# A change to a kernel

A Trainium2 kernel in Tile for eight cores. Each change is traced through the code before it is run; then its result is given, and at the end why.

## The inputs

From the reference program:

~~~python
kernel_name = 'mk_adj_preln_d2_adj_r2_1492f6'
_drawn_inputs = setup_float32
def setup_float32(seed: int=0):
    np.random.seed(seed)
    _w = jnp.asarray
    def _rec_inputs():
        import jax
        import jax.numpy as jnp
        _gk = jax.random.key(0)
        x = -0.0005207 + 1.001 * jax.random.normal(jax.random.fold_in(_gk, 1), (8192, 128), jnp.float32)
        _a = jax.random.bernoulli(jax.random.fold_in(_gk, 2), 0.000244141, (8192, 8192))
        _a = jnp.logical_or(_a, jnp.swapaxes(_a, -1, -2))
        _a = jnp.logical_or(_a, jnp.eye(8192, dtype=bool))
        _af = _a.astype(jnp.float32)
        adj = _af
        return (x, adj)
    x, adj = _rec_inputs()
    def _L0_gnn_setup():
        import jax, jax.numpy as jnp
        import numpy as np
        NEG_INF = -9000000000000000.0
        ALPHA = 0.2
        key = jax.random.key(0)
        ks = jax.random.split(key, 8)
        N, F = (4096, 128)
        h = jax.random.normal(ks[0], (N, F), dtype=jnp.float32)
        adj = jax.random.randint(ks[1], (N, N), 0, 2).astype(jnp.float32)
        W = jax.random.normal(ks[2], (F, F), dtype=jnp.float32) * 0.05
        a = jax.random.normal(ks[3], (2 * F, 1), dtype=jnp.float32) * 0.05
        w_ih = jax.random.normal(ks[4], (3 * F, F), dtype=jnp.float32) * 0.05
        w_hh = jax.random.normal(ks[5], (3 * F, F), dtype=jnp.float32) * 0.05
        b_ih = jax.random.normal(ks[6], (3 * F,), dtype=jnp.float32) * 0.05
        b_hh = jax.random.normal(ks[7], (3 * F,), dtype=jnp.float32) * 0.05
        return {'h': h, 'adj': adj, 'W': W, 'a': a, 'w_ih': w_ih, 'w_hh': w_hh, 'b_ih': b_ih, 'b_hh': b_hh}
    _L0_gnn_all = _L0_gnn_setup()
    _L0_gnn_in = {k: v for k, v in _L0_gnn_all.items() if k in ('W', 'a', 'w_ih', 'w_hh', 'b_ih', 'b_hh')}
    del _L0_gnn_all
    def _L1_gnn_setup():
        import jax, jax.numpy as jnp
        import numpy as np
        N_NODES = 8192
        D_FEAT = 128
        key = jax.random.key(0)
        k1, k2, k3 = jax.random.split(key, 3)
        x = jax.random.normal(k1, (N_NODES, D_FEAT), dtype=jnp.float32)
        adj_matrix = jax.random.uniform(k2, (N_NODES, N_NODES), dtype=jnp.float32) / N_NODES
        W = jax.random.normal(k3, (D_FEAT, D_FEAT), dtype=jnp.float32) / np.sqrt(D_FEAT)
        b = jnp.zeros((D_FEAT,), dtype=jnp.float32)
        return {'x': x, 'adj_matrix': adj_matrix, 'W': W, 'b': b}
    _L1_gnn_all = _L1_gnn_setup()
    _L1_gnn_in = {k: v for k, v in _L1_gnn_all.items() if k in ('W', 'b')}
    del _L1_gnn_all
    return {'x': x, 'adj': adj, 'L0_gnn_W': _L0_gnn_in['W'], 'L0_gnn_a': _L0_gnn_in['a'], 'L0_gnn_w_ih': _L0_gnn_in['w_ih'], 'L0_gnn_w_hh': _L0_gnn_in['w_hh'], 'L0_gnn_b_ih': _L0_gnn_in['b_ih'], 'L0_gnn_b_hh': _L0_gnn_in['b_hh'], 'L1_gnn_W': _L1_gnn_in['W'], 'L1_gnn_b': _L1_gnn_in['b']}
def setup_float32(seed=0):
    import zlib
    import numpy as np
    out = dict(_drawn_inputs(seed))
    spreads = {'L1_gnn_b': (0.0, 0.1)}
    factors = {'L0_gnn_a': 8.0, 'L0_gnn_b_hh': 4.693}
    for name, (base, spread) in spreads.items():
        noise = np.random.default_rng([zlib.crc32(name.encode()), seed]).standard_normal(out[name].shape)
        drawn = base * np.exp(spread * noise) if base else spread * noise
        out[name] = jnp.asarray(drawn.astype(out[name].dtype))
    for name, factor in factors.items():
        out[name] = (out[name] * factor).astype(out[name].dtype)
    return out
def setup_inputs():
    return {k: jnp.asarray(v).astype(jnp.bfloat16) for k, v in setup_float32(0).items()}
~~~

## The kernel

This version passes the check below.

~~~python
from concourse import mybir
import concourse.bass as bass
NC_ALL = ("core_a", "core_b", "hbm")
GROUPS = [list(range(8))]
A = mybir.AluOpType
F = mybir.ActivationFunctionType
BF = mybir.dt.bfloat16
F32 = mybir.dt.float32
I32 = mybir.dt.int32
ET = mybir.EngineType
AG = "R p f -> S p R f"
PW = 132
LIM = 36.0
LEAD = 4
def input_shard_spec():
    return {"x": (NC_ALL, None), "adj": (NC_ALL, None)}
def kernel(tc, ins, outs):
    with tc.manual_schedule(engines={ET.PE, ET.Activation, ET.DVE, ET.Pool, ET.SP}):
        body(tc, ins, outs)
def body(tc, ins, outs):
    nc = tc.nc
    out = outs[0]
    V, S, P, G = nc.vector, nc.scalar, nc.tensor, nc.gpsimd
    adj = ins["adj"].rearrange("(h p t) c -> h p t c", h=2, p=128, t=4)
    with tc.sbuf_pool(name="cst", bufs=1) as cst, \
            tc.sbuf_pool(name="stg", bufs=3) as stg, \
            tc.sbuf_pool(name="wrk", bufs=1) as wrk, \
            tc.sbuf_pool(name="xp", bufs=4) as xp, \
            tc.sbuf_pool(name="mp", bufs=2) as mp, \
            tc.sbuf_pool(name="tp", bufs=1) as tpool, \
            tc.psum_pool(name="pt", bufs=2) as ppt, \
            tc.psum_pool(name="pa", bufs=2) as ppa, \
            tc.psum_pool(name="pm", bufs=2) as ppm:
        def misc(name):
            return ppm.tile([128, 512], F32, name=name, tag="misc")
        def bank(name):
            return ppa.tile([128, 512], F32, name=name, tag="scr")
        order = [(hj, R) for hj in range(2) for R in range(8)]
        chs, pTs, Ts, Xs = {}, {}, {}, {}
        def load(n):
            h, (hj, R) = n // 16, order[n % 16]
            if n < 6:
                ch = tpool.tile([128, 4, 512], BF, name=f"ch{n}", tag=f"T{16 + n}")
            else:
                ch = stg.tile([128, 4, 512], BF, name="ch")
            chs[n] = ch
            if n == 4:
                V.memset(ch[:, 0, 0:2], 0.0)
            c0 = R * 1024 + hj * 512
            nc.sync.dma_start(out=ch[:], in_=adj[h][:, :, c0:c0 + 512])
        def trans(n, tjs=(0, 1, 2, 3)):
            if n not in pTs:
                pTs[n] = ppt.tile([128, 4, 512], BF, name="pT")
            pT = pTs[n]
            for tj in tjs:
                for t in range(4):
                    P.transpose(pT[:, tj, t * 128:(t + 1) * 128], chs[n][:, t, tj:tj + 509:4], ident[:])
        def evac(n, sl=slice(0, 4), eng="act"):
            key = (n // 16, order[n % 16])
            if key not in Ts:
                Ts[key] = tpool.tile([128, 4, 512], BF, name=f"T{n}", tag=f"T{n}")
            if eng == "act":
                S.activation(Ts[key][:, sl, :], pTs[n][:, sl, :], F.Copy)
            else:
                V.tensor_scalar(out=Ts[key][:, sl, :].bitcast(I32), in0=pTs[n][:, sl, :].bitcast(I32), scalar1=0, scalar2=None, op0=A.bitwise_or)
        def front(n):
            if n < 32:
                trans(n)
                evac(n)
                if 9 <= n + 3 < 32:
                    load(n + 3)
        Ms = {}
        WHOLE = (15, 31)
        def mask(n):
            T = Ts[n // 16, order[n % 16]]
            M = tpool.tile([128, 4, 512], BF, name=f"M{n}", tag=f"T{24 + n}") if n < 6 else mp.tile([128, 4, 512], BF, name="M")
            V.tensor_scalar(out=M[:], in0=T[:], scalar1=0.0, scalar2=None, op0=A.is_gt)
            Ms[n] = M
        def weigh(n):
            h, (hj, R) = n // 16, order[n % 16]
            X = xp.tile([128, 4, 512], BF, name="X")
            Xs[n] = X
            if n not in Ms:
                mask(n)
            M = Ms[n]
            for tj in (2, 3, 0, 1):
                c = R * 4 + tj
                V.tensor_scalar(out=X[:, tj, :], in0=rho[:, h, :], scalar1=rall[:, hj, c:c + 1], scalar2=1.0, op0=A.mult, op1=A.max)
                if tj == 3 and n not in WHOLE:
                    G.tensor_tensor(out=X[:, 2:4, :], in0=X[:, 2:4, :], in1=M[:, 2:4, :], op=A.mult)
            if n + 1 < 32 and n + 1 not in Ms:
                mask(n + 1)
            w = 4 if n in WHOLE else 2
            V.tensor_tensor(out=X[:, 0:w, :], in0=X[:, 0:w, :], in1=M[:, 0:w, :], op=A.mult)
        accs = {}
        def mm(n, tjs):
            if not 0 <= n < 32:
                return
            h, (hj, R) = n // 16, order[n % 16]
            for tj in tjs:
                for t in range(4):
                    P.matmul(accs[h][t // 2][:, (t % 2) * PW:(t % 2) * PW + 129],
                             lhsT=Xs[n][:, tj, t * 128:(t + 1) * 128],
                             rhs=whv[:, hj, R, tj, 0:129],
                             start=(n % 16 == 0 and tj == 0 and t % 2 == 0), stop=(n % 16 == 15 and tj == 3),
                             skip_group_check=True)
        xt = cst.tile([128, 2, 4, 128], BF, name="xt")
        xv = ins["x"].rearrange("(h p t) d -> h p t d", h=2, p=128, t=4)
        nc.sync.dma_start(out=xt[:, 0], in_=xv[0])
        wnat0 = cst.tile([128, 128], BF, name="wnat0")
        wnat = tpool.tile([128, 8, 128], BF, name="wnat", tag="T30")
        nc.scalar.dma_start(out=wnat0[:], in_=ins["L0_gnn_W"][:, :])
        avec = cst.tile([128, 2], BF, name="avec")
        nc.scalar.dma_start(out=avec[:], in_=ins["L0_gnn_a"].rearrange("(k f) o -> f (k o)", k=2))
        nc.sync.dma_start(out=xt[:, 1], in_=xv[1])
        for n in range(4):
            load(n)
        idf = cst.tile([128, 128], F32, name="idf")
        V.memset(idf[:], 0.0)
        G.affine_select(out=idf[:], in_=idf[:], pattern=[[-1, 128]], compare_op=A.not_equal, fill=1.0, base=0, channel_multiplier=1)
        nhalf = cst.tile([128, 8], F32, name="nhalf")
        V.memset(nhalf[:], -0.5)
        ones2 = cst.tile([2, 128], BF, name="ones2")
        V.memset(ones2[:], 1.0)
        bias = cst.tile([2, 512], BF, name="bias")
        V.memset(bias[:], 0.0)
        pays = [cst.tile([128, 4, PW], BF, name=f"pay{hj}") for hj in range(2)]
        for p in pays:
            V.memset(p[:, :, 129], 0.0)
        ident = cst.tile([128, 128], BF, name="ident")
        V.tensor_copy(ident[:], idf[:])
        b1row = cst.tile([1, 128], BF, name="b1row")
        wh = cst.tile([128, 2, 8, 4 * PW], BF, name="wh")
        whv = wh[:].rearrange("p h r (k f) -> p h r k f", f=PW)
        def stats(src, ntile, pre):
            st = wrk.tile([128, ntile, 6], F32, name=pre + "st")
            for k in range(ntile):
                V.bn_stats(out=st[:, k, :], in_=src(k))
            return stats_b(st, ntile, pre)
        def stats_a(h):
            st = wrk.tile([128, 4, 6], F32, name=f"a{h}st")
            for k in range(4):
                V.bn_stats(out=st[:, k, :], in_=xt[:, h, k, :])
            return st, 4, f"a{h}"
        def stats_b(st, ntile, pre):
            mv = wrk.tile([128, ntile, 2], F32, name=pre + "mv")
            rs = wrk.tile([128, ntile], F32, name=pre + "rs")
            for k in range(ntile):
                V.bn_aggr(out=mv[:, k, :], in_=st[:, k, :])
            V.tensor_scalar(out=rs[:], in0=mv[:, :, 1], scalar1=1e-5, scalar2=None, op0=A.add)
            G.tensor_tensor(out=rs[:], in0=rs[:], in1=nhalf[:, 0:ntile], op=A.pow)
            return mv, rs
        xf = xt[:].rearrange("p h t d -> p (h t) d")
        hn = cst.tile([128, 8, 128], BF, name="hn")
        hT = cst.tile([128, 8, 128], BF, name="hT")
        wT = cst.tile([128, 8, 128], BF, name="wT")
        wmat = cst.tile([128, 130], BF, name="wmat")
        wsb = cst.tile([128, 128], BF, name="wsb")
        rho = cst.tile([128, 2, 512], BF, name="rho")
        rall = cst.tile([128, 2, 32], F32, name="rall")
        dl = cst.tile([128, 2, 4], F32, name="dl")
        def norm(h, mv, rs, ts=(0, 1, 2, 3)):
            for t in ts:
                V.tensor_scalar(out=hn[:, 4 * h + t, :], in0=xf[:, 4 * h + t, :], scalar1=mv[:, t, 0:1], scalar2=rs[:, t:t + 1], op0=A.subtract, op1=A.mult)
        def flip(h):
            flip_pe(h)
            flip_dve(h)
        pxs = {}
        def flip_dve(h):
            V.tensor_scalar(out=hT[:, 4 * h:4 * h + 4, :], in0=pxs[h], scalar1=0.0, scalar2=None, op0=A.max)
        def flip_pe(h):
            px = misc("px")
            pv = px[:, 0:256].bitcast(BF).rearrange("p (k i) -> p k i", k=4)
            for t in range(4):
                P.transpose(pv[:, t, :], hn[:, 4 * h + t, :], ident[:])
            pxs[h] = pv
        def project(hj, mid=lambda: None):
            pay = pays[hj]
            pwh = [bank("pwh") for _ in range(2)]
            for t in range(4):
                P.matmul(pwh[t // 2][:, (t % 2) * 130:(t % 2) * 130 + 130], lhsT=hT[:, 4 * hj + t, :], rhs=wmat[:], start=t % 2 == 0, stop=True, skip_group_check=True)
            mid()
            vs = [w[:, 0:260].rearrange("p (k f) -> p k f", f=130) for w in pwh]
            pv = pay[:].rearrange("p (b k) f -> p b k f", b=2)
            dv = dl[:, hj, :].rearrange("p (b k) -> p b k", b=2)
            for b in range(2):
                V.tensor_scalar(out=dv[:, b, :], in0=vs[b][:, :, 129], scalar1=-LIM, scalar2=LIM, op0=A.max, op1=A.min)
            S.activation(dl[:, hj, :], dl[:, hj, :], F.Exp, scale=0.2)
            for b in range(2):
                V.tensor_copy(pv[:, b, :, 130], vs[b][:, :, 129])
            for b in range(2):
                V.tensor_tensor(out=pv[:, b, :, 131], in0=vs[b][:, :, 129], in1=pv[:, b, :, 130], op=A.subtract)
            V.tensor_copy(pay[:, :, 128], dl[:, hj, :])
            for b in range(2):
                V.tensor_tensor(out=pv[:, b, :, 0:128], in0=vs[b][:, :, 0:128], in1=dv[:, b, :].unsqueeze(2).to_broadcast([128, 2, 128]), op=A.mult)
        def rows(h):
            pr = misc("pr")
            P.matmul(pr[:], lhsT=wsb[:], rhs=hT[:, 4 * h:4 * h + 4, :], start=True, stop=True)
            S.activation(rho[:, h, :], pr[:], F.Exp, scale=0.8)
        def bound(h):
            V.tensor_scalar(out=rho[:, h, :], in0=rho[:, h, :], scalar1=3.2e12, scalar2=None, op0=A.min)
        def cols(hj):
            whc = wh[:, hj].rearrange("p r (k f) -> p (r k) f", f=PW)
            V.tensor_tensor(out=rall[:, hj, :], in0=whc[:, :, 130], in1=whc[:, :, 131], op=A.add)
            V.tensor_scalar(out=rall[:, hj, :], in0=rall[:, hj, :], scalar1=-LIM, scalar2=LIM, op0=A.max, op1=A.min)
            S.activation(rall[:, hj, :], rall[:, hj, :], F.Exp, scale=0.8)
        warm = misc("warm")
        for _ in range(36):
            P.matmul(warm[:, 0:128], lhsT=ident[:], rhs=ident[:], start=True, stop=True)
        def send(cc, hj):
            inc = cc.remote_dma_broadcast_einops(wh[:, hj], pays[hj][:].rearrange("p k f -> p (k f)"), remote_sem=cc.sems[hj], repeat=AG)
            cc.wait_inc(cc.sems[hj], inc, acquire=[wh[:, hj]])
        with tc.collective(replica_groups=GROUPS, shared_outs=[wh[:, 0], wh[:, 1]], sems=2) as cc:
            pw = misc("pw")
            pwv = pw[:].bitcast(BF).rearrange("p (k i) -> p k i", k=8)
            P.transpose(pwv[:, 0, :], wnat0[:], ident[:])
            S.copy(wT[:, 0, :], pwv[:, 0, :])
            stt0 = stats_a(0)
            mv0, rs0 = stats_b(*stt0)
            V.tensor_copy(wmat[:, 0:128], wnat0[:])
            pwa = misc("pwa")
            P.matmul(pwa[:, 0:2], lhsT=wT[:, 0, :], rhs=avec[:], start=True, stop=True)
            S.copy(wmat[:, 128:130], pwa[:, 0:2])
            S.copy(wsb[:], pwa[:, 0:1].to_broadcast([128, 128]))
            stt1 = stats_a(1)
            norm(0, mv0, rs0)
            lo, hi = slice(0, 2), slice(2, 4)
            flip_pe(0)
            trans(0, (0, 1))
            evac(0, lo)
            mv1, rs1 = stats_b(*stt1)
            flip_dve(0)
            project(0, lambda: norm(1, mv1, rs1, (0, 1)))
            send(cc, 0)
            rows(0)
            trans(0, (2, 3))
            for n in range(4, 9):
                load(n)
            bound(0)
            norm(1, mv1, rs1, (2, 3))
            evac(0, hi, "dve")
            flip_pe(1)
            flip_dve(1)
            trans(1, (0, 1))
            evac(1, lo)
            project(1)
            send(cc, 1)
        trans(1, (2, 3))
        evac(1, hi)
        mask(0)
        cols(0)
        trans(2)
        evac(2)
        front(3)
        b_ih = ins["L0_gnn_b_ih"].rearrange("(o n) -> o n", o=1)
        b_hh = ins["L0_gnn_b_hh"].rearrange("(o n) -> o n", o=1)
        w1T = wT[:, 1, :]
        wihT = wT[:, 2:5, :].rearrange("p g e -> p (g e)")
        whhT = wT[:, 5:8, :].rearrange("p g e -> p (g e)")
        b1b = cst.tile([128, 128], F32, name="b1b")
        def late_loads():
            nc.sync.dma_start(out=wnat[:, 1, :], in_=ins["L1_gnn_W"][:, :])
            nc.sync.dma_start(out=wnat[:, 2:5, :], in_=ins["L0_gnn_w_ih"].rearrange("(g e) f -> e g f", g=3))
            nc.sync.dma_start(out=wnat[:, 5:8, :], in_=ins["L0_gnn_w_hh"].rearrange("(g e) f -> e g f", g=3))
            nc.sync.dma_start(out=bias[0:1, 0:384], in_=b_ih)
            nc.sync.dma_start(out=bias[1:2, 0:256], in_=b_hh[:, 0:256])
            nc.sync.dma_start(out=bias[1:2, 384:512], in_=b_hh[:, 256:384])
            nc.sync.dma_start(out=b1row[:], in_=ins["L1_gnn_b"].rearrange("(o n) -> o n", o=1))
        def late_weights():
            pw = misc("pw2")
            pwv = pw[:].bitcast(BF).rearrange("p (k i) -> p k i", k=8)
            for k in range(1, 8):
                P.transpose(pwv[:, k, :], wnat[:, k, :], ident[:])
            S.copy(wT[:, 1:8, :], pwv[:, 1:8, :])
            pb1 = misc("pb1")
            P.matmul(pb1[:, 0:128], lhsT=ones2[0:1, :], rhs=b1row[:], start=True, stop=True)
            S.copy(b1b[:], pb1[:, 0:128])
        h2all = {}
        st8 = {}
        def t_norm(h):
            acc = accs[h]
            rden = wrk.tile([128, 2, 2], F32, name="rden")
            hp = wrk.tile([128, 4, 128], BF, name="hp")
            for b in range(2):
                av = acc[b][:, 0:2 * PW].rearrange("p (t f) -> p t f", f=PW)
                V.reciprocal(rden[:, b, :], av[:, :, 128])
                V.tensor_tensor(out=hp[:, 2 * b:2 * b + 2, :], in0=av[:, :, 0:128], in1=rden[:, b, :].unsqueeze(2).to_broadcast([128, 2, 128]), op=A.mult)
            st8["hp"] = hp
            st8["hpT"] = wrk.tile([128, 4, 128], BF, name="hpT")
            st8["gT"] = wrk.tile([128, 4, 128], BF, name="gT")
            for b in range(2):
                st8["rz", b] = wrk.tile([128, 2, 256], BF, name=f"rz{b}")
                st8["q", b] = wrk.tile([128, 2, 128], F32, name=f"q{b}")
                st8["n", b] = wrk.tile([128, 2, 128], BF, name=f"n{b}")
                st8["g", b] = wrk.tile([128, 2, 128], BF, name=f"g{b}")
                st8["h2", b] = wrk.tile([128, 2, 128], BF, name=f"h2_{b}")
        def t_hpT(h, b):
            if ("php", h) not in st8:
                php = bank("php")
                st8["php", h] = php[:, 0:256].bitcast(BF).rearrange("p (k i) -> p k i", k=4)
            phv = st8["php", h]
            for t in (2 * b, 2 * b + 1):
                P.transpose(phv[:, t, :], st8["hp"][:, t, :], ident[:])
            S.copy(st8["hpT"][:, 2 * b:2 * b + 2, :], phv[:, 2 * b:2 * b + 2, :])
        def t_gates_pre(h, o, k):
            P.matmul(o, lhsT=ones2[:], rhs=bias[:], start=True, stop=False, skip_group_check=True)
            P.matmul(o[:, 0:256], lhsT=hT[:, 4 * h + k, :], rhs=whhT[:, 0:256], start=False, stop=False, skip_group_check=True)
            P.matmul(o[:, 384:512], lhsT=hT[:, 4 * h + k, :], rhs=whhT[:, 256:384], start=False, stop=False, skip_group_check=True)
        def t_gates(o, k):
            P.matmul(o[:, 0:384], lhsT=st8["hpT"][:, k, :], rhs=wihT, start=False, stop=True, skip_group_check=True)
        def t_sig(pg, b, sl):
            S.activation(st8["rz", b][:, sl, :], pg[:, :, 0:256], F.Sigmoid)
        def t_q(pg, b, sl):
            q = st8["q", b]
            V.tensor_tensor(out=q[:, sl, :], in0=st8["rz", b][:, sl, 0:128], in1=pg[:, :, 384:512], op=A.mult)
            V.tensor_tensor(out=q[:, sl, :], in0=q[:, sl, :], in1=pg[:, :, 256:384], op=A.add)
        def t_tanh(b):
            S.activation(st8["n", b][:], st8["q", b][:], F.Tanh)
        def t_w(h, b, E=V):
            k0 = 4 * h + 2 * b
            e, xs = st8["g", b], xf[:, k0:k0 + 2, :]
            E.tensor_tensor(out=e[:], in0=st8["rz", b][:, :, 128:256], in1=hn[:, k0:k0 + 2, :], op=A.mult)
            E.tensor_tensor(out=xs, in0=xs, in1=e[:], op=A.add)
        def t_x1(h, b):
            k0 = 4 * h + 2 * b
            e, xs = st8["g", b], xf[:, k0:k0 + 2, :]
            V.scalar_tensor_tensor(out=e[:], in0=st8["rz", b][:, :, 128:256], scalar=1.0, in1=st8["n", b][:], op0=A.subtract, op1=A.mult)
            V.tensor_tensor(out=xs, in0=xs, in1=e[:], op=A.subtract)
            mv, st8["rs", b] = stats(lambda i: xs[:, i, :], 2, f"b{b}")
            for i in range(2):
                V.tensor_scalar(out=e[:, i, :], in0=xs[:, i, :], scalar1=mv[:, i, 0:1], scalar2=None, op0=A.subtract)
        def t_gT(h, b):
            if ("pgt", h) not in st8:
                pgt = bank("pgt")
                st8["pgt", h] = pgt[:, 0:256].bitcast(BF).rearrange("p (k i) -> p k i", k=4)
            pgv = st8["pgt", h]
            for i in range(2):
                P.transpose(pgv[:, 2 * b + i, :], st8["g", b][:, i, :], ident[:])
            S.activation(st8["gT"][:, 2 * b:2 * b + 2, :], pgv[:, 2 * b:2 * b + 2, :], F.Relu)
        def t_h2_pe(h, b, ph2=None):
            if ph2 is None:
                ph2 = bank("ph2")
            st8["ph2", b] = ph2
            for i in range(2):
                P.matmul(ph2[:, i * 128:(i + 1) * 128], lhsT=st8["gT"][:, 2 * b + i, :], rhs=w1T, start=True, stop=True)
        def t_h2_out(h, b, cc):
            h2, ph2 = st8["h2", b], st8["ph2", b]
            for i in range(2):
                V.scalar_tensor_tensor(out=h2[:, i, :], in0=ph2[:, i * 128:(i + 1) * 128], scalar=st8["rs", b][:, i:i + 1], in1=b1b[:], op0=A.mult, op1=A.add)
            inc = cc.remote_dma_broadcast_einops(h2all[h, b][:], h2[:].rearrange("p t f -> p (t f)"), remote_sem=cc.sems[b], repeat=AG)
            cc.wait_inc(cc.sems[b], inc, acquire=[h2all[h, b][:]])
        def spread_tail():
            one = slice(0, 1), slice(1, 2)
            pg = {}
            def gates(b):
                for i in range(2):
                    pg[b, i] = bank("pg")[:].rearrange("p (o f) -> p o f", o=1)
                    t_gates_pre(0, pg[b, i][:, 0, :], 2 * b + i)
                    t_gates(pg[b, i][:, 0, :], 2 * b + i)
                    t_sig(pg[b, i], b, one[i])
            t_norm(0)
            yield
            t_hpT(0, 0)
            t_hpT(0, 1)
            yield
            yield
            gates(0)
            yield
            for i in range(2):
                t_q(pg[0, i], 0, one[i])
            yield
            t_tanh(0)
            gates(1)
            yield
            t_w(0, 0)
            t_x1(0, 0)
            for i in range(2):
                t_q(pg[1, i], 1, one[i])
            yield
            t_gT(0, 0)
            t_tanh(1)
            yield
            t_w(0, 1)
            t_x1(0, 1)
            yield
            for b in range(2):
                h2all[0, b] = stg.tile([128, 8, 256], BF, name=f"ha0{b}", tag="ch")
            with tc.collective(replica_groups=GROUPS, shared_outs=[h2all[0, 0][:], h2all[0, 1][:]], sems=2) as cc:
                t_h2_pe(0, 0)
                t_gT(0, 1)
                yield
                t_h2_out(0, 0, cc)
                yield
                t_h2_pe(0, 1)
                yield
                t_h2_out(0, 1, cc)
            yield
        def last_pre(pg):
            pg[0] = ppt.tile([128, 2, 512], F32, name="pg0", tag="pT")
            pg1 = ppt.tile([128, 2, 512], F32, name="pg1", tag="pT")
            pg[1] = [pg1[:, i, :] for i in range(2)]
            for i in range(2):
                t_gates_pre(1, pg[0][:, i, :], i)
            for i in range(2):
                t_gates_pre(1, pg[1][i], 2 + i)
        def last_tail(pg, cc):
            t_norm(1)
            scr = [misc(f"scr{i}") for i in range(2)]
            st8["php", 1] = scr[0][:, 0:256].bitcast(BF).rearrange("p (k i) -> p k i", k=4)
            st8["pgt", 1] = scr[0][:, 256:512].bitcast(BF).rearrange("p (k i) -> p k i", k=4)
            some_l1(1)
            t_hpT(1, 0)
            t_hpT(1, 1)
            some_l1(1)
            for i in range(2):
                t_gates(pg[0][:, i, :], i)
            t_sig(pg[0], 0, slice(0, 2))
            t_w(1, 0, G)
            for i in range(2):
                t_gates(pg[1][i], 2 + i)
                t_sig(pg[1][i].rearrange("p (o f) -> p o f", o=1), 1, slice(i, i + 1))
            t_w(1, 1, G)
            some_l1(7)
            t_q(pg[0], 0, slice(0, 2))
            t_tanh(0)
            for i in range(2):
                t_q(pg[1][i].rearrange("p (o f) -> p o f", o=1), 1, slice(i, i + 1))
            t_tanh(1)
            t_x1(1, 0)
            t_gT(1, 0)
            t_x1(1, 1)
            some_l1(2)
            t_h2_pe(1, 0, scr[1][:, 0:256])
            t_h2_out(1, 0, cc)
            some_l1(1)
            t_gT(1, 1)
            some_l1(1)
            t_h2_pe(1, 1, scr[1][:, 256:512])
            t_h2_out(1, 1, cc)
        L1 = {}
        def l1(p, ih, R, ts=(0, 1, 2, 3)):
            hj, b = p
            for i in range(2):
                for t in ts:
                    P.matmul(L1[ih][:, t * 128:(t + 1) * 128],
                             lhsT=Ts[ih, (hj, R)][:, 2 * b + i, t * 128:(t + 1) * 128],
                             rhs=h2all[hj, b][:, R, i * 128:(i + 1) * 128],
                             start=(p == (0, 0) and R == 0 and i == 0 and t == 0),
                             stop=(p == (1, 1) and R == 7 and i == 1),
                             skip_group_check=True)
        early = [((0, b), ih, R) for b in range(2) for R in range(8) for ih in range(2)]
        def some_l1(k):
            for _ in range(k):
                if early:
                    l1(*early.pop(0))
        tail0 = None
        pg = {}
        fronts, nxt = {}, LEAD
        for n in range(32):
            cnt = 2 if n in (5, 8, 11, 14) else 1
            fronts[n] = range(nxt, min(nxt + cnt, 32))
            nxt += cnt
        fill = {26: 1, 27: 1, 28: 1, 29: 2, 30: 1}
        for n in range(32):
            if n == 0:
                accs[0] = [bank(f"acc0{b}") for b in range(2)]
            if n == 16:
                accs[1] = [misc(f"acc1{b}") for b in range(2)]
            for k in fronts.get(n, ()):
                front(k)
            weigh(n)
            if n == 17:
                tail0 = spread_tail()
            if tail0 is not None:
                next(tail0, None)
            if n == 4:
                cols(1)
            if n == 6:
                V.tensor_scalar(out=hn[:], in0=hn[:], scalar1=0.0, scalar2=None, op0=A.max)
            if n == 8:
                late_loads()
            if n == 11:
                rows(1)
            if n == 12:
                S.activation(dl[:, 0, 0:1], dl[:, 0, 0:1], F.Sigmoid)
            if n == 13:
                late_weights()
            if n == 14:
                bound(1)
            if n == 16:
                mm(14, (2, 3))
                mm(15, (0, 1, 2, 3))
            elif n == 17:
                mm(16, (0, 1))
            else:
                mm(n - 2, (2, 3))
                mm(n - 1, (0, 1))
            if tail0 is not None:
                next(tail0, None)
            if n == 28:
                last_pre(pg)
            if n == 24:
                for ih in range(2):
                    L1[ih] = bank(f"l1acc{ih}")
            some_l1(fill.get(n, 0))
        mm(30, (2, 3))
        for b in range(2):
            h2all[1, b] = xp.tile([128, 8, 256], BF, name=f"ha1{b}", tag="X")
        with tc.collective(replica_groups=GROUPS, shared_outs=[h2all[1, 0][:], h2all[1, 1][:]], sems=2) as cc:
            mm(31, (0, 1, 2, 3))
            last_tail(pg, cc)
        some_l1(99)
        pieces = [(0, 0, 2), (0, 2, 2), (1, 0, 2), (1, 2, 1), (1, 3, 1)]
        every = cst.tile([128, 8 * 1024], BF, name="every", tag="wh")
        ov = out.rearrange("(r h p t) f -> h p r t f", r=8, h=2, p=128, t=4)
        obs = [cst.tile([128, 512], BF, name=f"ob{ih}", tag=f"pay{ih}") for ih in range(2)]
        views, base = [], 0
        for (ih, t0, nt) in pieces:
            views.append(every[:, base:base + 8 * nt * 128].rearrange("p (r f) -> p r f", r=8))
            base += 8 * nt * 128
        for R in range(8):
            l1((1, 0), 0, R)
        with tc.collective(replica_groups=GROUPS, shared_outs=views, sems=len(pieces)) as cc:
            for k, (ih, t0, nt) in enumerate(pieces):
                if k == 2:
                    for R in range(8):
                        l1((1, 0), 1, R)
                for R in range(8):
                    l1((1, 1), ih, R, range(t0, t0 + nt))
                ob = obs[ih][:, 128 * t0:128 * (t0 + nt)]
                k0 = 4 * ih + t0
                V.tensor_tensor(out=ob, in0=L1[ih][:, 128 * t0:128 * (t0 + nt)], in1=xf[:, k0:k0 + nt, :].rearrange("p k f -> p (k f)"), op=A.add)
                inc = cc.remote_dma_broadcast_einops(views[k], ob, remote_sem=cc.sems[k], repeat=AG)
                cc.wait_inc(cc.sems[k], inc, acquire=[views[k]])
        for k, (ih, t0, nt) in enumerate(pieces):
            nc.sync.dma_start(out=ov[ih][:, :, t0:t0 + nt, :], in_=views[k].rearrange("p r (t f) -> p r t f", t=nt))
~~~

## The check

Each version is built for the chip and then run in the instruction-level simulator with its race detector on. The run must end, and the outputs must be finite and agree with the reference within bounds. A version can fail by a data race, a semaphore race, a deadlock, NaN or inf, wrong values, a read of memory that it has not written, or a refusal by the build. The simulator fills memory that was never written with NaN and refuses most reads of bytes that still belong to an earlier tile. Tile gives a tile its slot at its first write; tiles of one tag take their slots in the order in which the code first writes them, while other ready work may be reordered; a deadlock over slots is found when the kernel is built.

## Change 1, to the kernel above

~~~diff
--- before.py
+++ after.py
@@ -71,6 +71,7 @@
                     load(n + 3)
         Ms = {}
         WHOLE = (15, 31)
+        SHIFT = 26
         def mask(n):
             T = Ts[n // 16, order[n % 16]]
             M = tpool.tile([128, 4, 512], BF, name=f"M{n}", tag=f"T{24 + n}") if n < 6 else mp.tile([128, 4, 512], BF, name="M")
@@ -83,26 +84,33 @@
             if n not in Ms:
                 mask(n)
             M = Ms[n]
-            for tj in (2, 3, 0, 1):
+            shift = n >= SHIFT
+            for tj in (2, 3) if shift else ():
+                c = R * 4 + tj
+                S.activation(X[:, tj, :], rho[:, h, :], F.Relu, scale=rall[:, hj, c:c + 1], bias=mone[:])
+            if shift and n not in WHOLE:
+                G.tensor_tensor(out=X[:, 3, :], in0=X[:, 3, :], in1=M[:, 3, :], op=A.mult)
+            for tj in (0, 1) if shift else (2, 3, 0, 1):
                 c = R * 4 + tj
                 V.tensor_scalar(out=X[:, tj, :], in0=rho[:, h, :], scalar1=rall[:, hj, c:c + 1], scalar2=1.0, op0=A.mult, op1=A.max)
                 if tj == 3 and n not in WHOLE:
                     G.tensor_tensor(out=X[:, 2:4, :], in0=X[:, 2:4, :], in1=M[:, 2:4, :], op=A.mult)
             if n + 1 < 32 and n + 1 not in Ms:
                 mask(n + 1)
-            w = 4 if n in WHOLE else 2
+            w = 4 if n in WHOLE else 3 if shift else 2
             V.tensor_tensor(out=X[:, 0:w, :], in0=X[:, 0:w, :], in1=M[:, 0:w, :], op=A.mult)
         accs = {}
-        def mm(n, tjs):
+        def mm(n, tjs, lhs=None):
+            lhs = lhs or Xs
             if not 0 <= n < 32:
                 return
             h, (hj, R) = n // 16, order[n % 16]
             for tj in tjs:
                 for t in range(4):
                     P.matmul(accs[h][t // 2][:, (t % 2) * PW:(t % 2) * PW + 129],
-                             lhsT=Xs[n][:, tj, t * 128:(t + 1) * 128],
-                             rhs=whv[:, hj, R, tj, 0:129],
-                             start=(n % 16 == 0 and tj == 0 and t % 2 == 0), stop=(n % 16 == 15 and tj == 3),
+                             lhsT=lhs[n][:, tj, t * 128:(t + 1) * 128],
+                             rhs=whv[hj][:, R, tj, 0:129],
+                             start=(n % 16 == 0 and tj == 0 and t % 2 == 0), stop=(n % 16 == 15 and tj == 3 and lhs is Xs),
                              skip_group_check=True)
         xt = cst.tile([128, 2, 4, 128], BF, name="xt")
         xv = ins["x"].rearrange("(h p t) d -> h p t d", h=2, p=128, t=4)
@@ -130,8 +138,11 @@
         ident = cst.tile([128, 128], BF, name="ident")
         V.tensor_copy(ident[:], idf[:])
         b1row = cst.tile([1, 128], BF, name="b1row")
-        wh = cst.tile([128, 2, 8, 4 * PW], BF, name="wh")
-        whv = wh[:].rearrange("p h r (k f) -> p h r k f", f=PW)
+        whs = [cst.tile([128, 8, 4 * PW], BF, name=f"wh{hj}", tag=f"wh{hj}") for hj in range(2)]
+        wh = [w[:] for w in whs]
+        whv = [w[:].rearrange("p r (k f) -> p r k f", f=PW) for w in whs]
+        mone = cst.tile([128, 1], F32, name="mone")
+        V.memset(mone[:], -1.0)
         def stats(src, ntile, pre):
             st = wrk.tile([128, ntile, 6], F32, name=pre + "st")
             for k in range(ntile):
@@ -200,7 +211,7 @@
         def bound(h):
             V.tensor_scalar(out=rho[:, h, :], in0=rho[:, h, :], scalar1=3.2e12, scalar2=None, op0=A.min)
         def cols(hj):
-            whc = wh[:, hj].rearrange("p r (k f) -> p (r k) f", f=PW)
+            whc = wh[hj].rearrange("p r (k f) -> p (r k) f", f=PW)
             V.tensor_tensor(out=rall[:, hj, :], in0=whc[:, :, 130], in1=whc[:, :, 131], op=A.add)
             V.tensor_scalar(out=rall[:, hj, :], in0=rall[:, hj, :], scalar1=-LIM, scalar2=LIM, op0=A.max, op1=A.min)
             S.activation(rall[:, hj, :], rall[:, hj, :], F.Exp, scale=0.8)
@@ -208,9 +219,9 @@
         for _ in range(36):
             P.matmul(warm[:, 0:128], lhsT=ident[:], rhs=ident[:], start=True, stop=True)
         def send(cc, hj):
-            inc = cc.remote_dma_broadcast_einops(wh[:, hj], pays[hj][:].rearrange("p k f -> p (k f)"), remote_sem=cc.sems[hj], repeat=AG)
-            cc.wait_inc(cc.sems[hj], inc, acquire=[wh[:, hj]])
-        with tc.collective(replica_groups=GROUPS, shared_outs=[wh[:, 0], wh[:, 1]], sems=2) as cc:
+            inc = cc.remote_dma_broadcast_einops(wh[hj], pays[hj][:].rearrange("p k f -> p (k f)"), remote_sem=cc.sems[hj], repeat=AG)
+            cc.wait_inc(cc.sems[hj], inc, acquire=[wh[hj]])
+        with tc.collective(replica_groups=GROUPS, shared_outs=wh, sems=2) as cc:
             pw = misc("pw")
             pwv = pw[:].bitcast(BF).rearrange("p (k i) -> p k i", k=8)
             P.transpose(pwv[:, 0, :], wnat0[:], ident[:])
@@ -284,7 +295,11 @@
             for b in range(2):
                 av = acc[b][:, 0:2 * PW].rearrange("p (t f) -> p t f", f=PW)
                 V.reciprocal(rden[:, b, :], av[:, :, 128])
-                V.tensor_tensor(out=hp[:, 2 * b:2 * b + 2, :], in0=av[:, :, 0:128], in1=rden[:, b, :].unsqueeze(2).to_broadcast([128, 2, 128]), op=A.mult)
+                if h == 1:
+                    V.tensor_tensor(out=hp[:, 2 * b:2 * b + 2, :], in0=av[:, :, 0:128], in1=rden[:, b, :].unsqueeze(2).to_broadcast([128, 2, 128]), op=A.mult)
+                else:
+                    for t in range(2):
+                        S.activation(hp[:, 2 * b + t, :], av[:, t, 0:128], F.Copy, scale=rden[:, b, t:t + 1])
             st8["hp"] = hp
             st8["hpT"] = wrk.tile([128, 4, 128], BF, name="hpT")
             st8["gT"] = wrk.tile([128, 4, 128], BF, name="gT")
@@ -347,8 +362,8 @@
             h2, ph2 = st8["h2", b], st8["ph2", b]
             for i in range(2):
                 V.scalar_tensor_tensor(out=h2[:, i, :], in0=ph2[:, i * 128:(i + 1) * 128], scalar=st8["rs", b][:, i:i + 1], in1=b1b[:], op0=A.mult, op1=A.add)
-            inc = cc.remote_dma_broadcast_einops(h2all[h, b][:], h2[:].rearrange("p t f -> p (t f)"), remote_sem=cc.sems[b], repeat=AG)
-            cc.wait_inc(cc.sems[b], inc, acquire=[h2all[h, b][:]])
+            inc = cc.remote_dma_broadcast_einops(h2all[h, b], h2[:].rearrange("p t f -> p (t f)"), remote_sem=cc.sems[b], repeat=AG)
+            cc.wait_inc(cc.sems[b], inc, acquire=[h2all[h, b]])
         def spread_tail():
             one = slice(0, 1), slice(1, 2)
             pg = {}
@@ -383,9 +398,10 @@
             t_w(0, 1)
             t_x1(0, 1)
             yield
-            for b in range(2):
-                h2all[0, b] = stg.tile([128, 8, 256], BF, name=f"ha0{b}", tag="ch")
-            with tc.collective(replica_groups=GROUPS, shared_outs=[h2all[0, 0][:], h2all[0, 1][:]], sems=2) as cc:
+            ha0 = cst.tile([128, 2, 8, 256], BF, name="ha0", tag="wh0")
+            for b in range(2):
+                h2all[0, b] = ha0[:, b]
+            with tc.collective(replica_groups=GROUPS, shared_outs=[h2all[0, 0], h2all[0, 1]], sems=2) as cc:
                 t_h2_pe(0, 0)
                 t_gT(0, 1)
                 yield
@@ -457,10 +473,10 @@
         pg = {}
         fronts, nxt = {}, LEAD
         for n in range(32):
-            cnt = 2 if n in (5, 8, 11, 14) else 1
+            cnt = 2 if n in (5, 10) else 1
             fronts[n] = range(nxt, min(nxt + cnt, 32))
             nxt += cnt
-        fill = {26: 1, 27: 1, 28: 1, 29: 2, 30: 1}
+        fill = {28: 1, 29: 1, 30: 1}
         for n in range(32):
             if n == 0:
                 accs[0] = [bank(f"acc0{b}") for b in range(2)]
@@ -469,6 +485,8 @@
             for k in fronts.get(n, ()):
                 front(k)
             weigh(n)
+            if n >= SHIFT:
+                mm(n, (2, 3), Ms)
             if n == 17:
                 tail0 = spread_tail()
             if tail0 is not None:
@@ -479,13 +497,13 @@
                 V.tensor_scalar(out=hn[:], in0=hn[:], scalar1=0.0, scalar2=None, op0=A.max)
             if n == 8:
                 late_loads()
-            if n == 11:
+            if n == 2:
                 rows(1)
-            if n == 12:
+            if n == 16:
                 S.activation(dl[:, 0, 0:1], dl[:, 0, 0:1], F.Sigmoid)
-            if n == 13:
+            if n == 14:
                 late_weights()
-            if n == 14:
+            if n == 5:
                 bound(1)
             if n == 16:
                 mm(14, (2, 3))
@@ -505,19 +523,18 @@
             some_l1(fill.get(n, 0))
         mm(30, (2, 3))
         for b in range(2):
-            h2all[1, b] = xp.tile([128, 8, 256], BF, name=f"ha1{b}", tag="X")
-        with tc.collective(replica_groups=GROUPS, shared_outs=[h2all[1, 0][:], h2all[1, 1][:]], sems=2) as cc:
+            h2all[1, b] = xp.tile([128, 8, 256], BF, name=f"ha1{b}", tag="X")[:]
+        with tc.collective(replica_groups=GROUPS, shared_outs=[h2all[1, 0], h2all[1, 1]], sems=2) as cc:
             mm(31, (0, 1, 2, 3))
             last_tail(pg, cc)
         some_l1(99)
         pieces = [(0, 0, 2), (0, 2, 2), (1, 0, 2), (1, 2, 1), (1, 3, 1)]
-        every = cst.tile([128, 8 * 1024], BF, name="every", tag="wh")
         ov = out.rearrange("(r h p t) f -> h p r t f", r=8, h=2, p=128, t=4)
         obs = [cst.tile([128, 512], BF, name=f"ob{ih}", tag=f"pay{ih}") for ih in range(2)]
-        views, base = [], 0
-        for (ih, t0, nt) in pieces:
-            views.append(every[:, base:base + 8 * nt * 128].rearrange("p (r f) -> p r f", r=8))
-            base += 8 * nt * 128
+        views = []
+        for k, (ih, t0, nt) in enumerate(pieces):
+            pool, tag = (stg, "ch") if k < 3 else (mp, "M")
+            views.append(pool.tile([128, 8, nt * 128], BF, name=f"every{k}", tag=tag)[:])
         for R in range(8):
             l1((1, 0), 0, R)
         with tc.collective(replica_groups=GROUPS, shared_outs=views, sems=len(pieces)) as cc:
~~~

### Trace

1. Hunks in order.
 - `SHIFT = 26`: a constant.
 - `weigh`: for n >= 26, ACT writes X tj 2 and 3 as a Relu with bias `mone`; Pool multiplies only tj 3; DVE multiplies width 3 (4 for n=31).
 - `mm`: gains `lhs`; `whv` becomes a list.
 - `wh`: split into two tiles, tags `wh0` and `wh1`; `mone` is added.
 - `cols`, `send` and the first collective: reindexed.
 - `t_norm`: for h=0, ACT does the scaling with F.Copy.
 - `t_h2_out`: takes views.
 - `ha0`: leaves `stg` tag "ch" for `cst` tag "wh0".
 - `fronts` and `fill`: slower.
 - `rows(1)`, `bound(1)`, the Sigmoid and `late_weights`: moved.
 - `every`: split over "ch" and "M" slots.

2. Does the shifted algebra hold? For tj 2 and 3, X becomes Relu(rho*rall - 1), then is multiplied by M. `mm(n, (2, 3), Ms)` adds M times the same `whv[hj][:, R, tj, 0:129]`. The sum is M*max(rho*rall, 1), as before. For n=26, Pool covers tj 3 and DVE covers 0..2. For n=31, w=4 covers all. Every column is masked once, so the values hold.

3. Flags: `start` needs n % 16 == 0, and the added matmuls have n >= 26, so none clears bits. The accs[1] banks were begun by `mm(16, (0, 1))`. The last `mm(31)` sets stop at tj 3. This closes.

4. Operands: `mone` is [128,1] F32, set by `V.memset(mone[:], -1.0)` before any use. The scale is an F32 [128,1] column. The Trainium skill's ScalarE page allows scale and bias as per-partition pointers. F.Copy with scale `rden[:, b, t:t + 1]` reads PSUM and writes SBUF; `V.reciprocal` writes rden first. The Relu input stays below about 1e25, finite in bf16.

5. M slots: `mp` has two. weigh(26) writes M27 and weigh(27) writes M28, which needs M26's slot. M26's readers are weigh(26) and `mm(26, (2, 3), Ms)`, both earlier in the code. No cycle.

6. Fronts by hand: n=0 gives 4, n=4 gives 8, n=5 gives 9 and 10, n=9 gives 14, n=10 gives 15 and 16, and then front(n+6). At n=16 that is 22, at n=22 it is 28 and at n=25 it is 31. weigh(n) needs T of n and, for mask(n+1), T of n+1, and both are earlier. Front 24 at n=18 takes T24, held by M0, long read. Front 30 at n=24 takes T30 from `wnat`, read at n=14. Front(28) at n=22 issues `load(31)`, the last load.

7. Moved work: `rows(1)` at n=2 reads hT half 1, written by `flip_dve(1)` before the loop. `bound(1)` at n=5 precedes the first use of rho[:, 1] at n=16. `late_weights` at n=14 follows `late_loads` at n=8, and its misc banks come before accs[1] at n=16. The gates first run at n=18. All ordered.

8. Space: wh was 2*8*528*2 = 16896 bytes; now it is two of 8448. ha0 is 2*8*256*2 = 8192 bytes and fits in wh0. every0..2 take 4096 bytes in "ch" slots of 4096; every3 and every4 take 2048 in "M" slots. Only `mone` grows.

9. When is wh0 last read, and when does ha0 claim it? The tag has one slot. hj is 0 for n % 16 < 8, so `whv[0]` is read for n=16..23. The last such read is `mm(23, (2, 3))`, issued at n=25 through `mm(n - 2, (2, 3))`.

10. The generator: steps 1 and 2 run at n=17, 3 and 4 at n=18, 5 and 6 at n=19, 7 and 8 at n=20, 9 and 10 at n=21, 11 and 12 at n=22, 13 at n=23. Step 10 creates `ha0` and enters the collective with `shared_outs=[h2all[0, 0], h2all[0, 1]]`, after the matmuls of n=21. Step 11 at n=22 sends b=0. So the claim stands at n=21 or 22 in code order, while reads of wh0 continue to n=25. ha0 cannot have the slot until `mm(23, (2, 3))` has finished.

11. Could that wait be harmless? It is, if the blocked queue carries nothing that `mm(23, (2, 3))` needs. `tc.manual_schedule` names all five engines, so the printed order is taken as each queue's order. The lines do not show which engine announces the buffers or issues the broadcast, so each is tried.
 - Pool, blocked at n=21 or 22: the multiply `G.tensor_tensor(out=X[:, 2:4, :]...)` of weigh(23) comes later on Pool, and `mm(23, (2, 3))` reads that X. Cycle, at either point.
 - SP, blocked at entry in n=21: `load(31)` at n=22 stands behind it; `trans(31)` in front(31) at n=25 precedes `mm(23, (2, 3))` on PE. Cycle. Blocked only at step 11: no load remains, and the wait may resolve at n=25.
 - ACT, blocked at entry: evac(28) stands behind it, pT has two slots, so trans(30) at n=24 stalls PE. Cycle.
 - DVE or PE: weigh(23) or the matmul itself stands behind it. Cycle.

12. Did the old home carry the same load? Old ha0 tiles took "ch" slots. At n=21 the old schedule had front(29) done, and front(30) came at the start of n=22 with its load already issued at n=19. That short wait needed no later Pool, ACT or SP work. The new wait spans four trips and needs work from Pool, DVE and ACT.

13. The remaining tiles: ha1 in "X" waits for X28 and X29, read by n=30. every0..2 wait for ch29..31, transposed by n=25. every3 and every4 wait for M30 and M31, read by n=31. All are earlier in the code.

14. Weighing: arithmetic, flags, operands, PSUM and space hold. The one fault is ha0 claiming `wh0` at n=21/22 before its readers of n=22..25. On most placements of the collective's instructions this closes a ring over slots, which the build would report. It escapes only if the claim waits on SP at the send and nothing waits earlier. The forecast is a deadlock.

Verdict before the run: it deadlocks (chance of passing: 27 in 100).

### Result

The version deadlocked.

~~~text
concourse.bass_interp.DeadlockException: Deadlock detected!
Tile ha0_1550 (needed by I-1551, InstRemoteDMABroadcastHostgenTriggerAnt from kernel.py::404) is waiting for a slot of tag 'wh0' of pool 'cst' (bufs=1); all of that tag's slots are held by wh0_157.
Tile M_1637 (needed by I-1638, InstTensorScalarPtr from kernel.py::78) is waiting for a slot of tag 'M' (without tag= or offset=, a tile's tag is its name) of pool 'mp' (bufs=2); all of that tag's slots are held by M_1516, M_1586.
If the tiles on a line above must be live at the same time, raise bufs= for their tag or give some of them another tag.
Core 0, ins I-1552, InstRegisterAlu from kernel.py::404 deadlocked waiting for instruction I-1551, InstRemoteDMABroadcastHostgenTriggerAnt from kernel.py::404 to start in instruction I-1552
Core 0, ins I-1583, InstTensorTensor from kernel.py::97 deadlocked waiting for instruction I-1552, InstRegisterAlu from kernel.py::404 to start in instruction I-1583
Core 0, ins I-1591, InstRemoteDMABroadcastHostgenTriggerAnt from kernel.py::365 deadlocked waiting for instruction I-1551, InstRemoteDMABroadcastHostgenTriggerAnt from kernel.py::404 to complete in instruction I-1591
Core 0, ins I-1591, InstRemoteDMABroadcastHostgenTriggerAnt from kernel.py::365 deadlocked waiting for instruction I-1552, InstRegisterAlu from kernel.py::404 to start in instruction I-1591
Core 0, ins I-1591, InstRemoteDMABroadcastHostgenTriggerAnt from kernel.py::365 deadlocked waiting for instruction I-1583, InstTensorTensor from kernel.py::97 to start in instruction I-1591
Core 0, ins I-1592, InstRemoteWaitInc from kernel.py::366 deadlocked waiting for instruction I-1591, InstRemoteDMABroadcastHostgenTriggerAnt from kernel.py::365 to complete in instruction I-1592
Core 0, ins I-1592, InstRemoteWaitInc from kernel.py::366 deadlocked waiting for instruction I-1551, InstRemoteDMABroadcastHostgenTriggerAnt from kernel.py::404 to start in instruction I-1592
[cut]
~~~

## Trying a fix

Steps 10 and 11 found it: line 404, I-1551, wants `wh0` for ha0_1550; I-1583 of line 97 queues behind. The tile line shows M_1637 also waiting; the message is cut. A repair needs slots free without later Pool work; step 12 points to `stg` tag "ch".

~~~diff
--- before.py
+++ after.py
@@ -399,7 +399,6 @@
             t_x1(0, 1)
             yield
-            ha0 = cst.tile([128, 2, 8, 256], BF, name="ha0", tag="wh0")
-            for b in range(2):
-                h2all[0, b] = ha0[:, b]
+            for b in range(2):
+                h2all[0, b] = stg.tile([128, 8, 256], BF, name=f"ha0{b}", tag="ch")[:]
             with tc.collective(replica_groups=GROUPS, shared_outs=[h2all[0, 0], h2all[0, 1]], sems=2) as cc:
                 t_h2_pe(0, 0)
~~~

At n=21 the three slots hold ch28, ch29 and ch30. The new tiles wait for trans(28) and trans(29), at n=22 and n=23 on PE, ahead of any matmul needing Pool's delayed products. load(31) then waits for trans(30) at n=24, before trans(31) at n=25. every0..2 reuse the three slots after some_l1(99). No bytes are added to the pools. The remaining risk is a value or race fault in the shifted weighing. Chance of passing: 83 in 100.

The patched version passed the check.

The run confirms that the deadlock is gone and the outputs hold in the simulator; it was not run on a chip. The patch cures the fault. It gives up one part of the change, the move of `ha0` out of "ch": Pool's entry at n=21 again shares three slots with the loads, and `load(31)` comes behind both `ha0` tiles. That these slots gate as forecast is recounted, not shown by the pass.

## Why change 1 failed

The rule, from the check's text and the message: a tile takes its slot at its first write, after the old holder's readers, and under `tc.manual_schedule` work queued behind that write waits. If one of those readers needs that queued work, neither can run. Before the change `wh` shared its tag only with `every`, written after the loop. `ha0` took "ch" slots, whose old holders needed just their transposes, and no later Pool work.

On a chip. The build stops while the instructions are being ordered, so no program exists and nothing reaches a chip.

The trace in hindsight. Steps 9 to 11 decided it: last `wh0` read at n=25, entry at n=21, later Pool work behind the entry. Step 11 did not know the engine and tried each; the message fits its Pool branch, at the entry rather than the send. It named the multiply of weigh(23); that of weigh(22) already stands behind the entry and likely is the one the message shows. Its product is read by `mm(22, (2, 3))` at n=24, itself a reader of `wh0`, so the ring closes there. M_1637 is then a consequence: it is M24, and it waits for the slot of M22, which that multiply reads.

Step 13 is false in "X28 and X29, read by n=30": `mm(29, (2, 3))` is issued at n=31. Its conclusion survives, since `ha1` comes after the loop.

Step 12's contrast recounts correctly: the old "ch" slots needed only the transposes of ch29 and ch30, the latter at n=22. In the patched version, with the slower fronts, they are ch28 and ch29, transposed at n=22 and n=23. No second fault was named, and the run showed none.

To carry over. When a buffer moves to a tag whose slots are all held, find the last read of the old holder whose slot it takes, counting the lag of a software-pipelined loop. Compare it with the first claim, then see whether that claim's queue holds later work that those readers need.
